# A change to a kernel

A Trainium2 kernel in raw Bass. Each change is traced through the code before it is run; then its result is given, and at the end why.

## The inputs

The reference program's inputs, by name, type and shape:

~~~text
x: float32 [4, 512, 128]
ctx_768: float32 [4, 32, 96]
mask_BxS2_bf1: bool [4, 32]
g_xattn: float32 [2]
g_ffn: float32 [2]
L0_xattn_Wq: float32 [128, 512]
L0_xattn_Wk: float32 [96, 512]
L0_xattn_Wv: float32 [96, 512]
L0_xattn_Wout: float32 [512, 128]
L0_xattn_bout: float32 [128]
L0_ffn_Wg: float32 [128, 8]
L0_ffn_w1: float32 [128, 512]
L0_ffn_w2: float32 [512, 128]
L1_xattn_Wq: float32 [128, 128]
L1_xattn_Wk: float32 [96, 128]
L1_xattn_Wv: float32 [96, 128]
L1_xattn_Wo: float32 [128, 128]
L1_ffn_Wg: float32 [8, 128]
L1_ffn_routing_bias: float32 [8]
L1_ffn_W1: float32 [8, 341, 128]
L1_ffn_W2: float32 [8, 341, 128]
L1_ffn_W3: float32 [8, 128, 341]
L1_ffn_Ws1: float32 [341, 128]
L1_ffn_Ws2: float32 [341, 128]
L1_ffn_Ws3: float32 [128, 341]
~~~

## The kernel

This version passes the check below. Parts that the changes do not touch are left out, as marked.

~~~python
import concourse.bass as bass
from concourse import mybir
from contextlib import ExitStack
ROWS, D = 128, 128
UNITS, TILES = 4, 16
PER_UNIT = TILES // UNITS
UTOK = ROWS * PER_UNIT
KEYS, CTX = 32, 96
HEADS = (8, 16)
HEAD_DIM = (64, 8)
DFF0 = 512
CH0 = DFF0 // ROWS
EXPERTS = 8
HID = D * 2 * 4 // 3
FULL = HID // ROWS
REST = HID - FULL * ROWS
PACK = ROWS // EXPERTS
PACKED = REST // PACK
ENDS = REST - PACKED * PACK
NG = FULL * (1 + EXPERTS) + PACKED + 1
FIRST_GATED = FULL
GATED = NG - FIRST_GATED
CCOLS = 3 * ROWS
PER_LOAD = 3
LOADS = NG // PER_LOAD
# ... lines 26 to 31 left out
LNS = 3 * UNITS
EPS = 1e-5
F32_EPS = 1.1920928955078125e-07
LOWEST_BF16 = -3.3895313892515355e38
def flamingo_kernel(nc, x, ctx_wk0, wv0, wq0t, wo0, wkv1, square_w, small, bout, mask, ff0, ew,
                    gate_scratch, out):
    f32, f32r, bf16 = mybir.dt.float32, mybir.dt.float32r, mybir.dt.bfloat16
    ALU, ACT, AX = mybir.AluOpType, mybir.ActivationFunctionType, mybir.AxisListType
    ctx = ExitStack()
    with ctx:
        def sb(name, shape, dt=f32):
            return ctx.enter_context(nc.sbuf_tensor(name, shape, dt))
        def sem(name):
            return ctx.enter_context(nc.semaphore(name))
        X = sb("X", [ROWS, TILES, D])
# ... lines 47 to 51 left out
        GH = [sb(f"g{i}_hi", [ROWS, UNITS, HEADS[i] * KEYS], f32r) for i in range(2)]
        GL = [sb(f"g{i}_lo", [ROWS, UNITS, HEADS[i] * KEYS], f32r) for i in range(2)]
        VW = [sb(f"vw{i}", [ROWS, UNITS * HEADS[i] // 4, D]) for i in range(2)]
# ... lines 55 to 62 left out
        SC = [arena[:, UTOK * i:UTOK * (i + 1)] for i in range(6)]
        PTS = arena[:, 6 * UTOK:14 * UTOK].rearrange("p (i c n) -> p i c n", i=2, c=4)
# ... lines 65 to 69 left out
        KB = arena[:, 0:UNITS * UTOK].rearrange("p (u n) -> p u n", u=UNITS)
        VB = VW[1][:].rearrange("p (u c) n -> p u (c n)", u=UNITS)
        PT = [PTS[:, t // 4, t % 4].rearrange("p (c n) -> p c n", c=4) for t in range(8)]
        raw = [ew_raw[:, 0], ew_raw[:, 1]] + [arena[:, 6 * UTOK + n * PER_LOAD * CCOLS:6 * UTOK + (n + 1) * PER_LOAD * CCOLS]
                                              for n in range(3)]
        RAW_OF = (0, 1, 0, 2, 3, 4, 1, 0, 2)
# ... lines 76 to 83 left out
        WB_PACKED, WB_LAST = EXPERTS, EXPERTS + 1
# ... lines 85 to 95 left out
        tg = sb("tg", [ROWS, 4])
# ... lines 97 to 102 left out
        mhalf = sb("mhalf", [ROWS, PER_UNIT])
        rs = sb("rs", [ROWS, LNS + 1, PER_UNIT])
        cmat = sb("cmat", [ROWS, ROWS])
        wq1c = sb("wq1c", [ROWS, D])
# ... lines 107 to 109 left out
        ssum = sb("ssum", [ROWS, 6, HEADS[1]])
        srec = sb("srec", [ROWS, 6, HEADS[1]])
        gl = sb("gl", [ROWS, PER_UNIT, EXPERTS])
        gs = sb("gs", [ROWS, PER_UNIT, EXPERTS])
        ge = sb("ge", [ROWS, PER_UNIT, EXPERTS])
        gq = sb("gq", [ROWS, PER_UNIT, EXPERTS])
        gp = sb("gp", [ROWS, PER_UNIT, EXPERTS])
        gt = sb("gt", [ROWS, PER_UNIT, EXPERTS])
        gr = sb("gr", [ROWS, PER_UNIT, EXPERTS])
        gw = sb("gw", [ROWS, PER_UNIT, EXPERTS])
        go = sb("go", [ROWS, PER_UNIT, EXPERTS])
        g4 = sb("g4", [ROWS, 6, PER_UNIT])
        w0 = sb("w0", [ROWS, 2, PER_UNIT])
        BANK = [ctx.enter_context(nc.psum_tensor(f"bank{i}", [ROWS, 512], f32)) for i in range(8)]
        XT, AUX, OT, OB = BANK[0], BANK[1], BANK[6], BANK[7]
        in_k0, in_wq0, in_wo0, in_wv0 = sem("in_k0"), sem("in_wq0"), sem("in_wo0"), sem("in_wv0")
        in_square, in_kv1, in_small = sem("in_square"), sem("in_kv1"), sem("in_small")
        in_x = [sem(f"in_x{u}") for u in range(UNITS)]
        in_ew = [sem(f"in_ew{n}") for n in range(1 + LOADS)]
        raw_rounded, raw_split = sem("raw_rounded"), sem("raw_split")
        consts = sem("consts")
        wq0_c, wq1_c, w_step, cmat_done = sem("wq0_centred"), sem("wq1_centred"), sem("w_step"), sem("cmat_done")
        w1_ps, w1_hi, w1_lo = sem("w1_ps"), sem("w1_hi_done"), sem("w1_lo_done")
        tanh_done, mask_done = sem("tanh_done"), sem("mask_done")
        k0_ps, v0_ps, k0_sb, v0_sb = sem("k0_ps"), sem("v0_ps"), sem("k0_sb"), sem("v0_sb")
        kv1_ps, kv1_done, kvb_done = sem("kv1_ps"), sem("kv1_done"), sem("kvb_done")
        g_ps = [sem(f"g{i}_ps") for i in range(2)]
        g_hi = [sem(f"g{i}_hi_done") for i in range(2)]
        g_lo = [sem(f"g{i}_lo_done") for i in range(2)]
        vw_ps = [sem(f"vw{i}_ps") for i in range(2)]
        vw_sb = [sem(f"vw{i}_sb") for i in range(2)]
# ... lines 141 to 156 left out
        h0_ps, h0_hi, h0_lo = sem("h0_ps"), sem("h0_hi"), sem("h0_lo")
        gate_ps, gate_sb, gate_step = sem("gate_ps"), sem("gate_sb"), sem("gate_step")
        glT_ps, glT_sb, gl_ps, chain = sem("glT_ps"), sem("glT_sb"), sem("gl_ps"), sem("gate_chain")
        top_sub, top_exp = sem("top_sub"), sem("top_exp")
        gate_sub, gate_exped, w1_done = sem("gate_sub"), sem("gate_exp"), sem("w1_done")
        wT_ps, wT_sb, w_out = sem("wT_ps"), sem("wT_sb"), sem("w_out")
        wb_in = [sem(f"wb_in{i}") for i in range(EXPERTS + 2)]
        h_ps, v_ps, silu_done, act_done = sem("h_ps"), sem("v_ps"), sem("silu_done"), sem("act_done")
        act_hi, act_lo = sem("act_hi_done"), sem("act_lo_done")
        act_gated, sum_sb, last_slot = sem("act_gated"), sem("sum_sb"), sem("last_slot_free")
        stored = sem("stored")
        def xt(u):
            return slice(u * UTOK, (u + 1) * UTOK)
        def heads_of(view, n):
            return view.rearrange("p (h j) -> p h j", h=n)
        LAG_EXP, LAG_SUM, LAG_NORM, LAG_PT, LAG_AV, LAG_RES = 1, 1, 2, 3, 4, 5
        STEPS = TILES + LAG_RES
        TAIL_GLT, TAIL_GLT_SB, TAIL_GL, TAIL_EXP, TAIL_WT = 15, 16, 16, 17, 18
        TAIL_GATES = {17: (0, 1, 2), 18: (3, 4, 5, 6, 7)}
        LN_AT, C_AT = 10, 5
        HBANK = BANK[2:5]
        def unit_ends(t):
            return 0 <= t < TILES and t % PER_UNIT == PER_UNIT - 1
        AHEAD, SUM_AT, BACK_AT, RES_AT, EDGE = 3, 2, 1, 4, 5
        UP = BANK[2:6]
        def hbank(j):
            return UP[2 * j % 4]
        def vbank(j):
            return UP[(2 * j + 1) % 4]
        def gates_of(c):
            if c < FULL * (1 + EXPERTS):
                return c // FULL - 1, ROWS
            return (WB_PACKED, ROWS) if c < NG - 1 else (WB_LAST, EXPERTS * ENDS)
        P_STATS, P_AGGR, P_VAR, P_RSTD, P_NORM, P_XT, P_HI, P_LO = 5, 6, 7, 7, 9, 8, 12, 12
        P_GLT, P_GLT_SB, P_GL, P_EXP, P_WT, P_WT_SB = 10, 14, 12, 17, 18, 22
        GATE_STEPS = (15, 16, 16, 17, 17, 18, 19, 20)
        CHAIN = 12
        block = ctx.enter_context(nc.Block())
        @block.sync
        def _(sp):
# ... lines 197 to 215 left out
            def gate_weights(u):
# ... lines 217 to 220 left out
                for n in range(EXPERTS + 2):
# ... lines 222 to 229 left out
                    else:
                        k = PACK if n == WB_PACKED else ENDS
                        sp.dma_start(wb[n][0:EXPERTS * k, :],
                                     gate_scratch[rows, None, :].to_broadcast([EXPERTS, k, UTOK])).then_inc(wb_in[n], 16)
            for u in range(UNITS + 1):
                if u < UNITS:
# ... lines 236 to 241 left out
        def _(pool):
# ... lines 243 to 252 left out
            def inverse_std(q):
                pool.wait_ge(ln_var, q + 1)
                nc.gpsimd.tensor_tensor(rs[:, q, :], ve[:, q % 2, :], mhalf[:], ALU.pow).then_inc(ln_inv, 1)
            def split_low_0(part):
                w = slice(*PLAIN0[part])
                if part == 0:
                    pool.wait_ge(raw_rounded, 1)
                last = nc.gpsimd.tensor_tensor(ff0l[:, w], raw[0][:, w], ff0h[:, w].bitcast(f32), ALU.subtract)
                if part == 3:
                    last.then_inc(raw_split, 1)
            def split_low(n):
                pool.wait_ge(raw_rounded, n + 1)
                c = slice((n - 1) * PER_LOAD, n * PER_LOAD)
                nc.gpsimd.tensor_tensor(ewl[:, c, :],
                                        raw[RAW_OF[n]][:, 0:PER_LOAD * CCOLS].rearrange("p (c n) -> p c n", c=PER_LOAD),
                                        ewh[:, c, :].bitcast(f32), ALU.subtract).then_inc(raw_split, 1)
            def attention(i):
                nh = HEADS[i]
                for s in range(TILES + LAG_NORM):
                    t = s - LAG_NORM
                    if t >= 0:
                        pool.wait_ge(p_rec[i], t + 1)
                        v = heads_of(SC[t % 6][:, 0:nh * KEYS], nh)
                        nc.gpsimd.tensor_tensor(v, v, srec[:, t % 6, 0:nh, None].to_broadcast([ROWS, nh, KEYS]),
                                                ALU.mult).then_inc(p_norm[i], 1)
                    if s < TILES:
                        pool.wait_ge(s_max[i], s + 1)
                        v = heads_of(SC[s % 6][:, 0:nh * KEYS], nh)
                        nc.gpsimd.tensor_tensor(v, v, smax[:, s % 6, 0:nh, None].to_broadcast([ROWS, nh, KEYS]),
                                                ALU.subtract).then_inc(s_sub[i], 1)
                        if s % PER_UNIT == 1 and 2 * i * UNITS + s // PER_UNIT + 2 <= 3 * UNITS:
                            inverse_std(2 * i * UNITS + s // PER_UNIT + 2)
                    if i == 0 and s in (6, 8, 10, 12):
                        split_low_0(s // 2 - 3)
            def spread(dst, n, u):
                nc.gpsimd.tensor_tensor(
                    heads_of(dst[:, u, :], HEADS[1]),
                    kv1[:, n, None, u * KEYS:(u + 1) * KEYS].to_broadcast([D, HEADS[1], KEYS]),
                    hm_sb[:, :, None].to_broadcast([D, HEADS[1], KEYS]), ALU.mult).then_inc(kvb_done, 1)
            pool.wait_ge(in_square, 16)
            nc.gpsimd.tensor_scalar(cmat[:], ident, 1.0 / D, None, ALU.subtract).then_inc(cmat_done, 1)
            inverse_std(0)
            inverse_std(1)
# ... lines 296 to 306 left out
            def experts(u, j0, j1):
                for j in range(j0, j1):
                    c, r = j % NG, j % 3
                    if c >= FIRST_GATED:
# ... lines 311 to 314 left out
                        nc.gpsimd.tensor_tensor(act[0:rows, r, :], act[0:rows, r, :], wb[n][0:rows, :],
                                                ALU.mult).then_inc(act_gated, 1)
                    if j == P_RSTD and not isinstance(u, int):
                        pool.wait_ge(ln_var, u + (3 * UNITS + 2))
                        nc.gpsimd.tensor_tensor(rs[:, LNS, :], ve[:, 0, :], mhalf[:], ALU.pow).then_inc(ln_rstd, 1)
            experts(0, 0, EDGE)
            with pool.Fori(0, UNITS - 1) as u:
# ... lines 322 to 324 left out
        def _(act_e):
            act_e.dma_start(X[:, 0:PER_UNIT, :], x[0]).then_inc(in_x[0], 16)
            act_e.dma_start(wkv1_sb[:], wkv1).then_inc(in_kv1, 16)
            def round_high(n):
                act_e.wait_ge(in_ew[n], 16)
                if n == 0:
                    nc.scalar.activation(ff0h[:, W20:WG0], raw[0][:, W20:WG0], ACT.Copy)
                    nc.scalar.activation(ff0h[:, WG1:], raw[0][:, WG1:FF0COLS], ACT.Copy).then_inc(raw_rounded, 1)
                else:
                    nc.scalar.activation(ewh[:, (n - 1) * PER_LOAD:n * PER_LOAD, :],
                                         raw[RAW_OF[n]][:, 0:PER_LOAD * CCOLS].rearrange("p (c n) -> p c n", c=PER_LOAD),
                                         ACT.Copy).then_inc(raw_rounded, 1)
            def normalise(tiles):
                act_e.wait_ge(ln_rstd, 1)
                for k in tiles:
                    last = nc.scalar.activation(xn[:, 0, k, :], X[:, k, :], ACT.Identity,
                                                scale=rs[:, LNS, k:k + 1], bias=nmr[:, k:k + 1])
                if k == PER_UNIT - 1:
                    last.then_inc(xn_done, 1)
            def centred_high(part):
                act_e.wait_ge(w1_ps, part + 1)
                w = slice(0, DFF0) if part == 0 else slice(WG0, WG0 + EXPERTS)
                nc.scalar.activation(ff0h[:, w], AUX[:, 0:DFF0 if part == 0 else EXPERTS], ACT.Copy).then_inc(w1_hi, 1)
            def transposed_high(q):
                act_e.wait_ge(xt_ps, q + 1)
                nc.scalar.activation(xth[:, xt(q % UNITS)], XT[:], ACT.Copy).then_inc(xt_hi, 1)
            def gate_weights_out(n):
                act_e.wait_ge(wT_ps, n + 1)
                if not isinstance(n, int):
                    act_e.wait_ge(w_out, n * 16)
                nc.scalar.activation(wT, AUX[0:EXPERTS, :], ACT.Copy).then_inc(wT_sb, 1)
            def gate_exp(n):
                act_e.wait_ge(top_sub, n + 1)
                nc.scalar.activation(ge[:], gq[:], ACT.Exp).then_inc(top_exp, 1)
            def gate_logits_out(n):
                act_e.wait_ge(glT_ps, n + 1)
                nc.scalar.activation(glT, AUX[0:EXPERTS, :], ACT.Copy).then_inc(glT_sb, 1)
            def attention(i):
                nh = HEADS[i]
                nch = nh // 4
                for s in range(TILES + LAG_PT):
                    if s < TILES:
                        act_e.wait_ge(s_ps[i], s + 1)
                        if s >= 6:
                            act_e.wait_ge(pt_ps[i], s - 5)
                        nc.scalar.activation(SC[s % 6][:, 0:nh * KEYS], BANK[2 + s % 2][:, 0:nh * KEYS],
                                             ACT.Copy).then_inc(s_sb[i], 1)
                        if s == 2 if i == 0 and s < PER_UNIT else s % PER_UNIT == 1:
                            transposed_high(2 * i * UNITS + s // PER_UNIT + 1)
                    if i == 1 and s < 3:
                        ffn_tail(UNITS - 1, s)
                    t = s - LAG_EXP
                    if 0 <= t < TILES:
                        u, k = divmod(t, PER_UNIT)
                        if k == 0:
                            act_e.wait_ge(ln_inv, 2 * i * UNITS + u + 1)
                        act_e.wait_ge(s_sub[i], t + 1)
                        nc.scalar.activation(SC[t % 6][:, 0:nh * KEYS], SC[t % 6][:, 0:nh * KEYS], ACT.Exp,
                                             scale=rs[:, 2 * i * UNITS + u, k:k + 1]).then_inc(p_exp[i], 1)
                    if i == 1 and s == TILES + LAG_PT - 1:
                        silu_of(0, 0)
                    t = s - LAG_PT
                    if t >= 0:
                        act_e.wait_ge(pt_ps[i], t + 1)
                        if t >= 8:
                            act_e.wait_ge(o_ps[2 * i], t - 7)
                        nc.scalar.activation(PT[t % 8][:, 0:nch, :],
                                             BANK[4 + t % 2][:, 0:nch * ROWS].rearrange("p (c n) -> p c n", c=nch),
                                             ACT.Copy).then_inc(pt_sb[i], 1)
                    if i == 1 and s in (LN_AT, LN_AT + 1):
                        normalise((0, 1) if s == LN_AT else (2, 3))
                    if i == 0:
                        if s in (C_AT + 1, C_AT + 4):
                            centred_high((s - C_AT) // 4)
                        if s in (2, 3):
                            vw0_out(s - 2)
                        if s == 4:
                            act_e.wait_ge(in_small, 48)
                            nc.scalar.activation(tg[:], gains, ACT.Tanh).then_inc(tanh_done, 1)
                        if s in (5, TILES + 1):
                            round_high(s // TILES)
                    if i == 1 and s == TAIL_GLT_SB:
                        gate_logits_out(0)
                    if i == 1 and s == TAIL_EXP:
                        gate_exp(0)
            def silu_of(u, j):
                act_e.wait_ge(h_ps, u * NG + (j + 1))
                nc.scalar.activation(silu[:, j % 3, :], hbank(j)[:], ACT.Silu).then_inc(silu_done, 1)
            def vw0_out(half):
                act_e.wait_ge(vw_ps[0], half + 1)
                nc.scalar.activation(VW[0][:, 4 * half:4 * half + 4, :],
                                     (AUX, BANK[5])[half][:].rearrange("p (c n) -> p c n", c=4),
                                     ACT.Copy).then_inc(vw_sb[0], 1)
            def ffn_tail(u, part):
                if part == 0:
                    act_e.wait_ge(g_ps[1], u + 1)
                    nc.scalar.activation(GH[1][:, u, :], BANK[5][:], ACT.Copy).then_inc(g_hi[1], 1)
                if part == 2:
                    act_e.wait_ge(vw_ps[1], u + 1)
                    nc.scalar.activation(VW[1][:, 4 * u:4 * u + 4, :], BANK[5][:].rearrange("p (c n) -> p c n", c=4),
                                         ACT.Copy).then_inc(vw_sb[1], 1)
                if part == 1:
                    act_e.wait_ge(o_ps[1], u + 1)
                    if u >= 1:
                        act_e.wait_ge(b_ps[1], u)
                    nc.scalar.activation(oT[:], OT[:], ACT.Copy).then_inc(o1_sb, 1)
# ... lines 431 to 437 left out
            for n in range(2):
                nc.scalar.activation(
                    GH[0][:].rearrange("p b (h i j) -> p b h i j", h=4, i=2)[:, :, :, n, :],
                    BANK[6 + n][:].rearrange("p (h b j) -> p b h j", h=4, b=UNITS), ACT.Copy).then_inc(g_hi[0], 1)
            transposed_high(0)
            attention(0)
            for u in range(UNITS):
                for c in range(CH0):
                    g = u * CH0 + c
                    act_e.wait_ge(h0_ps, g + 1)
                    nc.scalar.activation(acth[:, g % 3, :], HBANK[g % 3][:], ACT.Relu).then_inc(h0_hi, 1)
                    if c < 3 and u:
                        ffn_tail(u - 1, c)
                    if c == 2:
                        transposed_high(UNITS + u + 1)
                    if c in (0, 3) and u * 2 + 2 + c // 3 <= LOADS:
                        round_high(u * 2 + 2 + c // 3)
                act_e.wait_ge(gate_sub, u + 1)
                nc.scalar.activation(ge[:], gq[:], ACT.Exp).then_inc(gate_exped, 1)
            attention(1)
            gate_weights_out(0)
            def high(u, j):
                if j % NG < FIRST_GATED:
                    act_e.wait_ge(act_done, u * NG + (j + 1))
                else:
                    act_e.wait_ge(act_gated, u * GATED + (j // NG * GATED + j % NG - FIRST_GATED + 1))
                nc.scalar.activation(acth[:, j % 3, :], act[:, j % 3, :], ACT.Copy).then_inc(act_hi, 1)
            def sum_out(u):
                act_e.wait_ge(o_ps[3], u + 1)
                nc.scalar.activation(acc, OT[:], ACT.Copy).then_inc(sum_sb, 1)
            def experts(u, j0, j1):
                for j in range(j0, j1):
                    if j >= 1:
                        silu_of(u, j)
# ... lines 472 to 494 left out
        def _(dve):
            count = [0]
            def link(ins):
                count[0] += 1
                ins.then_inc(gate_step, 1)
                dve.wait_ge(gate_step, count[0])
            def norm_stats(q):
                s, u = divmod(q, UNITS)
                if s == 0:
                    dve.wait_ge(in_x[u], 16)
                else:
                    dve.wait_ge(x_new[s - 1], u + 1)
                if q >= 2:
                    dve.wait_ge(ln_inv, q - 1)
                for k in range(PER_UNIT):
                    last = nc.vector.bn_stats(stats[:, k, :], X[:, u * PER_UNIT + k, :])
                last.then_inc(ln_step, 1)
            def norm_aggregate(q):
                dve.wait_ge(ln_step, 2 * q + 1)
                for k in range(PER_UNIT):
                    last = nc.vector.bn_aggr(mv[:, q % 2, k, :], stats[:, k, :])
                last.then_inc(ln_step, 1)
            def norm_variance(q):
                dve.wait_ge(ln_step, 2 * q + 2)
                nc.vector.tensor_scalar(ve[:, q % 2, :], mv[:, q % 2, :, 1], EPS, None, ALU.add).then_inc(ln_var, 1)
            def norm_scale():
                dve.wait_ge(ln_inv, LNS + 1)
                nc.vector.scalar_tensor_tensor(nmr[:], mv[:, LNS % 2, :, 0], -1.0, rs[:, LNS, :],
                                               ALU.mult, ALU.mult).then_inc(ln_rstd, 1)
            def centre_wq0():
                dve.wait_ge(in_wq0, 16)
                nc.vector.reduce_sum(wsum0[:], wq0_sb, AX.X).then_inc(w_step, 1)
                dve.wait_ge(w_step, 1)
                nc.vector.scalar_tensor_tensor(wq0_sb, wsum0[:, :, None].to_broadcast([ROWS, 4, D]), -1.0 / D, wq0_sb,
                                               ALU.mult, ALU.add).then_inc(wq0_c, 1)
            def centre_wq1():
                dve.wait_ge(in_square, 16)
                nc.vector.reduce_sum(wsum1[:, 0:1], wq1_sb, AX.X).then_inc(w_step, 1)
                dve.wait_ge(w_step, 2)
                nc.vector.tensor_scalar(wsum1[:, 1:2], wsum1[:, 0:1], 1.0 / D, None, ALU.mult).then_inc(w_step, 1)
                dve.wait_ge(w_step, 3)
                nc.vector.tensor_scalar(wq1c[:], wq1_sb, wsum1[:, 1:2], float(HEAD_DIM[1]) ** -0.5, ALU.subtract,
                                        ALU.mult).then_inc(wq1_c, 1)
            def centred_low(part):
                dve.wait_ge(w1_hi, part + 1)
                w = slice(0, DFF0) if part == 0 else slice(WG0, WG0 + EXPERTS)
                nc.vector.tensor_tensor(ff0l[:, w], AUX[:, 0:DFF0 if part == 0 else EXPERTS], ff0h[:, w].bitcast(f32),
                                        ALU.subtract).then_inc(w1_lo, 1)
            def spread(col, n=EXPERTS):
                return col.to_broadcast([ROWS, PER_UNIT, n])
            def top_two(u, part):
                if part == 0:
                    dve.wait_ge(gate_ps, u + 1)
                    dve.wait_ge(ln_inv, UNITS + u + 1)
                    nc.vector.tensor_tensor(gl[:], AUX[:, 0:PER_UNIT * EXPERTS].rearrange("p (k e) -> p k e", k=PER_UNIT),
                                            spread(rs[:, UNITS + u, :, None]), ALU.mult).then_inc(gate_sb, 1)
                    dve.wait_ge(gate_sb, u + 1)
                    for k in range(PER_UNIT):
                        last = nc.vector.max(gs[:, k, :], gl[:, k, :])
                    link(last)
                    nc.vector.tensor_tensor(gq[:], gs[:], spread(gs[:, :, 0:1]), ALU.subtract).then_inc(gate_sub, 1)
                if part == 1:
                    dve.wait_ge(gate_exped, u + 1)
                    nc.vector.reduce_sum(g4[:, 1, :], ge[:, :, 0:2], AX.X)
                    link(nc.vector.reduce_sum(g4[:, 0, :], ge[:], AX.X))
                    link(nc.vector.reciprocal(g4[:, 2, :], g4[:, 0, :]))
                if part == 2:
                    link(nc.vector.tensor_tensor(g4[:, 3, :], g4[:, 1, :], g4[:, 2, :], ALU.mult))
                    link(nc.vector.tensor_scalar(g4[:, 4, :], g4[:, 3, :], F32_EPS, None, ALU.max))
                if part == 3:
                    link(nc.vector.reciprocal(g4[:, 5, :], g4[:, 4, :]))
                    link(nc.vector.scalar_tensor_tensor(g4[:, 0, :], g4[:, 3, :], tg[:, 2:3], g4[:, 5, :],
                                                        ALU.mult, ALU.mult))
                    link(nc.vector.tensor_tensor(w0[:, u % 2, :], g4[:, 0, :], rs[:, UNITS + u, :], ALU.mult))
            def weighted_residual(u):
                dve.wait_ge(b_ps[1], u + 1)
                for k in range(PER_UNIT):
                    xk = X[:, u * PER_UNIT + k, :]
                    last = nc.vector.scalar_tensor_tensor(xk, OB[:, k * ROWS:(k + 1) * ROWS], w0[:, u % 2, k:k + 1],
                                                          xk, ALU.mult, ALU.add)
                last.then_inc(x_new[1], 1)
            def ffn_tail(u, c):
                if c == 0:
                    dve.wait_ge(g_hi[1], u + 1)
                    nc.vector.tensor_tensor(GL[1][:, u, :], BANK[5][:], GH[1][:, u, :].bitcast(f32),
                                            ALU.subtract).then_inc(g_lo[1], 1)
                top_two(u, 1 + c)
                if c == 2:
                    weighted_residual(u)
            def transposed_low(q):
                dve.wait_ge(xt_hi, q + 1)
                nc.vector.tensor_tensor(xtl[:, xt(q % UNITS)], XT[:], xth[:, xt(q % UNITS)].bitcast(f32),
                                        ALU.subtract).then_inc(xt_lo, 1)
            def attention(i):
                nh = HEADS[i]
                for s in range(STEPS):
                    q = 2 * i * UNITS + s // PER_UNIT + 1
                    norm_here = s < TILES and s % PER_UNIT == 1 and q + 1 <= 3 * UNITS
                    if s < TILES:
                        dve.wait_ge(s_sb[i], s + 1)
                        if i == 1 and s < 6:
                            dve.wait_ge(p_norm[0], TILES)
                        nc.vector.reduce_max(smax[:, s % 6, 0:nh], heads_of(SC[s % 6][:, 0:nh * KEYS], nh),
                                             AX.X).then_inc(s_max[i], 1)
                    if norm_here:
                        norm_aggregate(q + 1)
                    if i == 1 and s == LN_AT:
                        norm_scale()
                    t = s - LAG_SUM
                    if 0 <= t < TILES:
                        dve.wait_ge(p_exp[i], t + 1)
                        nc.vector.reduce_sum(ssum[:, t % 6, 0:nh], heads_of(SC[t % 6][:, 0:nh * KEYS], nh),
                                             AX.X).then_inc(p_sum[i], 1)
                    if norm_here:
                        norm_variance(q + 1)
                    if 0 <= t < TILES:
                        dve.wait_ge(p_sum[i], t + 1)
                        nc.vector.reciprocal(srec[:, t % 6, 0:nh], ssum[:, t % 6, 0:nh]).then_inc(p_rec[i], 1)
                    if s < TILES and s % PER_UNIT == 2:
                        transposed_low(q)
                    if i == 0 and s in (C_AT + 1, C_AT + 4):
                        centred_low((s - C_AT) // 4)
                    if i == 1 and s < 3:
                        ffn_tail(UNITS - 1, s)
                    if i == 1 and s == STEPS - 1:
                        dve.wait_ge(pt_ps[1], TILES)
                        activation(0, 0)
                    t = s - LAG_RES
                    if unit_ends(t):
                        residual(2 * i, t // PER_UNIT)
                    if s < TILES and s % PER_UNIT == 0 and q + 1 <= 3 * UNITS:
                        norm_stats(q + 1)
                    if i == 1:
                        for part in TAIL_GATES.get(s, ()):
                            top_four(0, part)
            def top_four(n, part):
                def linked(ins, at):
                    ins.then_inc(chain, 1)
                    dve.wait_ge(chain, n * CHAIN + at)
# ... lines 634 to 642 left out
                if part == 2:
                    linked(nc.vector.tensor_tensor(gq[:], gl[:], spread(gs[:, :, 0:1]), ALU.subtract), 3)
                    nc.vector.tensor_tensor(gt[:], gl[:], spread(gs[:, :, 3:4]), ALU.is_gt).then_inc(top_sub, 1)
                    dve.wait_ge(top_sub, n + 1)
                if part == 3:
# ... lines 648 to 661 left out
                if part == 7:
                    linked(nc.vector.reciprocal(g4[:, 2, :], g4[:, 1, :]), 12)
                    if not isinstance(n, int):
                        dve.wait_ge(wT_ps, n)
                    nc.vector.tensor_tensor(gw[:], gp[:], spread(g4[:, 2, :, None]), ALU.mult).then_inc(w1_done, 1)
            def residual(s, u):
                xu = X[:, u * PER_UNIT:(u + 1) * PER_UNIT, :]
                dve.wait_ge(o_ps[s], (u + 1) * PER_UNIT)
                dve.wait_ge(tanh_done, 1)
                nc.vector.scalar_tensor_tensor(xu, BANK[6 + u % 2][:].rearrange("p (k d) -> p k d", k=PER_UNIT),
                                               tg[:, s // 2:s // 2 + 1], xu, ALU.mult, ALU.add).then_inc(x_new[s], 1)
            def activation(u, j):
                dve.wait_ge(v_ps, u * NG + (j + 1))
                dve.wait_ge(silu_done, u * NG + (j + 1))
                nc.vector.tensor_tensor(act[:, j % 3, :], silu[:, j % 3, :], vbank(j)[:],
                                        ALU.mult).then_inc(act_done, 1)
            centre_wq0()
            for q in (0, 1):
# ... lines 680 to 683 left out
            for n in range(2):
# ... lines 685 to 687 left out
                nc.vector.tensor_tensor(v, BANK[6 + n][:].rearrange("p (h b j) -> p b h j", h=4, b=UNITS), w,
                                        ALU.subtract).then_inc(g_lo[0], 1)
            transposed_low(0)
            dve.wait_ge(v0_ps, 1)
# ... lines 692 to 694 left out
            dve.wait_ge(consts, 8)
            nc.vector.tensor_scalar(mask_b[0:1, :], mask_i[:], 1.0, -LOWEST_BF16, ALU.subtract,
                                    ALU.mult).then_inc(mask_done, 1)
            norm_stats(UNITS + 2)
            for u in range(UNITS):
                for c in range(CH0):
                    g = u * CH0 + c
                    dve.wait_ge(h0_hi, g + 1)
                    nc.vector.scalar_tensor_tensor(actl[:, g % 3, :], HBANK[g % 3][:], 0.0,
                                                   acth[:, g % 3, :].bitcast(f32), ALU.max,
                                                   ALU.subtract).then_inc(h0_lo, 1)
                    if c == 0:
                        norm_aggregate(UNITS + u + 2)
                    if c < 3 and u:
                        ffn_tail(u - 1, c)
                    if c == 0:
                        norm_variance(UNITS + u + 2)
                    if c == 2:
                        transposed_low(UNITS + u + 1)
                        top_two(u, 0)
                    if c == CH0 - 1 and u < UNITS - 1:
                        norm_stats(UNITS + u + 3)
            attention(1)
            def prepare(n, j):
                if j == P_STATS:
                    dve.wait_ge(x_new[2], UNITS)
                    for k in range(PER_UNIT):
                        last = nc.vector.bn_stats(stats[:, k, :], X[:, bass.ds(n * PER_UNIT + k, 1), :])
                    last.then_inc(ln_step, 1)
                if j == P_AGGR:
                    for k in range(PER_UNIT):
                        last = nc.vector.bn_aggr(mv[:, 0, k, :], stats[:, k, :])
                    last.then_inc(ln_step, 1)
                if j == P_VAR:
                    dve.wait_ge(ln_step, n * 2 + (6 * UNITS + 2))
                    nc.vector.tensor_scalar(ve[:, 0, :], mv[:, 0, :, 1], EPS, None, ALU.add).then_inc(ln_var, 1)
                if j in (P_NORM, P_NORM + 1):
                    dve.wait_ge(ln_rstd, n + 1)
# ... lines 733 to 738 left out
                if j == P_LO:
                    dve.wait_ge(xt_hi, n + (3 * UNITS + 1))
                    xs = bass.ds(n * UTOK, UTOK)
                    nc.vector.tensor_tensor(xtl[:, xs], XT[:], xth[:, xs].bitcast(f32), ALU.subtract).then_inc(xt_lo, 1)
                for part, at in enumerate(GATE_STEPS):
                    if j == at:
                        top_four(n, part)
            def expert_residual(u):
                dve.wait_ge(b_ps[3], u + 1)
                xu = X[:, bass.ds(u * PER_UNIT, PER_UNIT), :]
                nc.vector.scalar_tensor_tensor(xu, OB[:].rearrange("p (k d) -> p k d", k=PER_UNIT), tg[:, 3:4], xu,
                                               ALU.mult, ALU.add).then_inc(x_new[3], 1)
            def experts(u, j0, j1):
                for j in range(j0, j1):
# ... lines 753 to 764 left out
            def low(u, j):
                dve.wait_ge(act_hi, u * NG + (j + 1))
                nc.vector.tensor_tensor(actl[:, j % 3, :], act[:, j % 3, :], acth[:, j % 3, :].bitcast(f32),
                                        ALU.subtract).then_inc(act_lo, 1)
            experts(0, 0, EDGE)
            with dve.Fori(0, UNITS - 1) as u:
# ... lines 771 to 775 left out
        def _(pe):
            def product(out_, hi_lo, moving):
                (h, l), (mh, ml) = hi_lo, moving
                nc.tensor.matmul(out_, h, mh, start=True, stop=False)
                nc.tensor.matmul(out_, h, ml, start=False, stop=False)
                return nc.tensor.matmul(out_, l, mh, start=False, stop=True)
# ... lines 782 to 795 left out
            def transpose_back(u):
                pe.wait_ge(o1_sb, u + 1)
                if u >= 1:
                    pe.wait_ge(x_new[1], u)
                else:
                    pe.wait_ge(x_new[0], UNITS)
                for k in range(PER_UNIT):
                    last = nc.tensor.transpose(OB[:, k * ROWS:(k + 1) * ROWS], oT[:, k * ROWS:(k + 1) * ROWS],
                                               ident)
                last.then_inc(b_ps[1], 1)
            def attention(i, begin_next):
                nh = HEADS[i]
                nch, cols = nh // 4, nh * KEYS
                for s in range(TILES + LAG_AV):
                    if s < TILES:
                        u = s // PER_UNIT
                        if s % PER_UNIT == 0:
                            pe.wait_ge(xt_lo, 2 * i * UNITS + u + 1)
                            if i == 1:
                                pe.wait_ge(g_lo[1], u + 1)
                        if s >= 2:
                            pe.wait_ge(s_sb[i], s - 1)
                        tok = slice(s * ROWS, (s + 1) * ROWS)
                        bank = BANK[2 + s % 2][:, 0:cols]
                        nc.tensor.matmul(bank, xth[:, tok], GH[i][:, u, :], start=True, stop=False)
                        nc.tensor.matmul(bank, xth[:, tok], GL[i][:, u, :], start=False, stop=False)
                        last = nc.tensor.matmul(bank, xtl[:, tok], GH[i][:, u, :], start=False, stop=(i == 0))
                        if i == 1:
                            last = nc.tensor.matmul(
                                bank, first_row[:],
                                mask_b[:, u * KEYS:(u + 1) * KEYS].rearrange("p (h j) -> p h j", h=1).to_broadcast([ROWS, nh, KEYS]),
                                start=False, stop=True)
                        last.then_inc(s_ps[i], 1)
                    t = s - LAG_PT
                    if t in (0, 1):
                        pe.wait_ge(vw_sb[i], t + 1 if i == 0 else UNITS)
                    if 0 <= t < TILES:
                        pe.wait_ge(p_norm[i], t + 1)
                        if t >= 2:
                            pe.wait_ge(pt_sb[i], t - 1)
                        for c in range(nch):
                            last = nc.tensor.transpose(BANK[4 + t % 2][:, c * ROWS:(c + 1) * ROWS],
                                                       SC[t % 6][:, c * ROWS:(c + 1) * ROWS], ident)
                        last.then_inc(pt_ps[i], 1)
                    t = s - LAG_AV
                    if 0 <= t < TILES:
                        u, k = divmod(t, PER_UNIT)
                        pe.wait_ge(pt_sb[i], t + 1)
                        if k == 0 and u >= 2:
                            pe.wait_ge(x_new[2 * i], u - 1)
                        elif t == 0 and i == 1:
                            pe.wait_ge(x_new[1], UNITS)
                        o = BANK[6 + u % 2][:, k * ROWS:(k + 1) * ROWS]
                        for c in range(nch):
                            last = nc.tensor.matmul(o, PT[t % 8][:, c, :], VW[i][:, u * nch + c, :],
                                                    start=(c == 0), stop=(c == nch - 1))
                        last.then_inc(o_ps[2 * i], 1)
                    begin_next(s)
                    if s < TILES and (s == 1 if i == 0 and s < PER_UNIT else s % PER_UNIT == 0):
                        transpose_x(2 * i * UNITS + s // PER_UNIT + 1)
            def make_kv0(w, bank, done):
                for h in range(4):
                    last = nc.tensor.matmul(bank[:, h * ROWS:(h + 1) * ROWS], w[0:CTX, h * ROWS:(h + 1) * ROWS],
                                            ctx_sb, start=True, stop=True)
                last.then_inc(done, 1)
# ... lines 861 to 907 left out
                product(HBANK[g % 3][:], (ff0h[:, w], ff0l[:, w]), (xth[:, xt(u)], xtl[:, xt(u)])).then_inc(h0_ps, 1)
            def down0(g):
                u, c = divmod(g, CH0)
                pe.wait_ge(h0_lo, g + 1)
                if c == 0:
                    if u >= 1:
                        pe.wait_ge(o1_sb, u)
                    else:
                        pe.wait_ge(x_new[0], UNITS)
                w = slice(W20 + c * D, W20 + (c + 1) * D)
                nc.tensor.matmul(OT[:], ff0h[:, w], acth[:, g % 3, :], start=(c == 0), stop=False)
                nc.tensor.matmul(OT[:], ff0h[:, w], actl[:, g % 3, :], start=False, stop=False)
                return nc.tensor.matmul(OT[:], ff0l[:, w], acth[:, g % 3, :], start=False, stop=(c == CH0 - 1))
            def gate_logits(u):
                if u >= 1:
                    pe.wait_ge(gate_sb, u)
                w = slice(WG0, WG0 + EXPERTS)
                for k in range(PER_UNIT):
                    tok = slice(u * UTOK + k * ROWS, u * UTOK + (k + 1) * ROWS)
                    last = product(AUX[:, k * EXPERTS:(k + 1) * EXPERTS], (xth[:, tok], xtl[:, tok]),
                                   (ff0h[:, w], ff0l[:, w]))
                last.then_inc(gate_ps, 1)
            def make_g1(u):
                pe.wait_ge(kvb_done, 2 * u + 1)
                if u >= 1:
                    pe.wait_ge(vw_sb[1], u)
                if u == 0:
                    pe.wait_ge(wq1_c, 1)
                nc.tensor.matmul(BANK[5][:], wq1c[:], KB[:, u, :], start=True, stop=True).then_inc(g_ps[1], 1)
            def make_vw1(u):
                pe.wait_ge(kvb_done, 2 * u + 2)
                pe.wait_ge(g_lo[1], u + 1)
                for c in range(4):
                    last = nc.tensor.matmul(BANK[5][:, c * ROWS:(c + 1) * ROWS], VB[:, u, c * ROWS:(c + 1) * ROWS],
                                            wo1_sb, start=True, stop=True)
                last.then_inc(vw_ps[1], 1)
            def centre_w1(part):
                if part == 0:
                    pe.wait_ge(in_ew[0], 16)
                    pe.wait_ge(cmat_done, 1)
                    pe.wait_ge(vw_sb[0], 1)
                else:
                    pe.wait_ge(w1_lo, 1)
                w = slice(0, DFF0) if part == 0 else slice(WG0, WG0 + EXPERTS)
                nc.tensor.matmul(AUX[:, 0:DFF0 if part == 0 else EXPERTS], cmat[:], raw[0][:, w], start=True,
                                 stop=True).then_inc(w1_ps, 1)
            def begin_ffn(s):
                if s in (1, 2):
                    make_vw0(s - 1)
                if s in (C_AT, C_AT + 3):
                    centre_w1((s - C_AT) // 3)
                if s >= TILES + LAG_AV - 3:
                    up0(s - (TILES + LAG_AV - 3))
# ... lines 961 to 1014 left out
            def experts(u, j0, j1, last_up):
                for j in range(j0, j1):
                    if j + AHEAD <= last_up:
                        up(u, j + AHEAD)
                    if j == NG + BACK_AT:
                        back(u)
                    down(u, j)
                    if not isinstance(u, int):
                        prepare(u + 1, j)
            def back(u):
                pe.wait_ge(sum_sb, u + 1)
                pe.wait_ge(x_new[2], UNITS)
                for k in range(PER_UNIT):
                    last = nc.tensor.transpose(OB[:, k * ROWS:(k + 1) * ROWS], acc[:, k * ROWS:(k + 1) * ROWS], ident)
                last.then_inc(b_ps[3], 1)
            def gate_logits_t(n):
                w = slice(WG1, FF0COLS)
                xs = bass.ds(n * UTOK, UTOK)
                pe.wait_ge(xt_lo, n + (3 * UNITS + 1))
                product(AUX[:], (ff0h[:, w], ff0l[:, w]), (xth[:, xs], xtl[:, xs])).then_inc(glT_ps, 1)
            def gate_logits_back(n):
                for k in range(PER_UNIT):
                    last = nc.tensor.transpose(XT[:, k * EXPERTS:(k + 1) * EXPERTS],
                                               glT[:, k * ROWS:(k + 1) * ROWS], square_sb[0:EXPERTS, 0:EXPERTS])
                last.then_inc(gl_ps, 1)
            def gate_weights_t(n):
                pe.wait_ge(w1_done, n + 1)
                for k in range(PER_UNIT):
                    last = nc.tensor.transpose(AUX[0:EXPERTS, k * ROWS:(k + 1) * ROWS], gw[:, k, :], ident)
                last.then_inc(wT_ps, 1)
            def prepare(n, j):
                if j == P_XT:
                    pe.wait_ge(xn_done, n + 1)
                    for k in range(PER_UNIT):
                        last = nc.tensor.transpose(XT[:, k * ROWS:(k + 1) * ROWS], xn[:, 0, k, :], ident)
                    last.then_inc(xt_ps, 1)
                if j == P_GLT:
                    gate_logits_t(n)
                if j == P_GL:
                    gate_logits_back(n)
                if j == P_WT:
                    gate_weights_t(n)
# ... lines 1057 to 1079 left out
def kernel(**inputs):
# ... lines 1081 to 1084 left out
    def rows(w, n):
        out = np.zeros((n * ROWS, w.shape[1]), w.dtype)
        out[:w.shape[0]] = w
        return out.reshape(n, ROWS, w.shape[1]).transpose(1, 0, 2).reshape(ROWS, -1)
# ... lines 1089 to 1096 left out
    def hidden_rows(shared, routed):
        w = np.concatenate([shared[None], routed])
        w = np.concatenate([w, np.zeros((1 + EXPERTS, 1, D), w.dtype)], axis=1)
        return w[idx[..., 0], idx[..., 1]]
# ... lines 1101 to 1123 left out
    args = {k: nc.dram_tensor(k + "_dram", v.shape, mybir.dt.from_np(v.dtype), kind="ExternalInput").ap()
            for k, v in arrays.items()}
    scratch = nc.dram_tensor("gate_scratch", (UNITS * EXPERTS, UTOK), mybir.dt.float32, kind="Internal").ap()
    out = nc.dram_tensor("out_dram", (UNITS, ROWS, PER_UNIT, D), mybir.dt.float32, kind="ExternalOutput").ap()
# ... lines 1128 to 1132 left out
~~~

## The check

Each version is built for the chip and then run in the instruction-level simulator with its race detector on. The run must end, and the outputs must be finite and agree with the reference within bounds. A version can fail by a data race, a semaphore race, a deadlock, NaN or inf, wrong values, a read of memory that it has not written, or a refusal by the build. The simulator fills memory that was never written with NaN and refuses most reads of bytes that still belong to an earlier tile.

## Change 1, to the kernel above

~~~diff
--- before.py
+++ after.py
@@ -122,6 +122,9 @@
         w0 = sb("w0", [ROWS, 2, PER_UNIT])
         BANK = [ctx.enter_context(nc.psum_tensor(f"bank{i}", [ROWS, 512], f32)) for i in range(8)]
         XT, AUX, OT, OB = BANK[0], BANK[1], BANK[6], BANK[7]
+        fl, fs = (AUX[:, n * PER_UNIT * EXPERTS:(n + 1) * PER_UNIT * EXPERTS].rearrange("p (k e) -> p k e", k=PER_UNIT)
+                  for n in (1, 2))
+        f4 = AUX[:, 3 * PER_UNIT * EXPERTS:3 * PER_UNIT * EXPERTS + 4 * PER_UNIT].rearrange("p (i k) -> p i k", i=4)
         in_k0, in_wq0, in_wo0, in_wv0 = sem("in_k0"), sem("in_wq0"), sem("in_wo0"), sem("in_wv0")
         in_square, in_kv1, in_small = sem("in_square"), sem("in_kv1"), sem("in_small")
         in_x = [sem(f"in_x{u}") for u in range(UNITS)]
@@ -546,26 +549,27 @@
                 if part == 0:
                     dve.wait_ge(gate_ps, u + 1)
                     dve.wait_ge(ln_inv, UNITS + u + 1)
-                    nc.vector.tensor_tensor(gl[:], AUX[:, 0:PER_UNIT * EXPERTS].rearrange("p (k e) -> p k e", k=PER_UNIT),
+                    nc.vector.tensor_tensor(fl, AUX[:, 0:PER_UNIT * EXPERTS].rearrange("p (k e) -> p k e", k=PER_UNIT),
                                             spread(rs[:, UNITS + u, :, None]), ALU.mult).then_inc(gate_sb, 1)
                     dve.wait_ge(gate_sb, u + 1)
                     for k in range(PER_UNIT):
-                        last = nc.vector.max(gs[:, k, :], gl[:, k, :])
+                        last = nc.vector.max(fs[:, k, :], fl[:, k, :])
                     link(last)
-                    nc.vector.tensor_tensor(gq[:], gs[:], spread(gs[:, :, 0:1]), ALU.subtract).then_inc(gate_sub, 1)
+                    link(nc.vector.tensor_copy(g4[:, 0, :], fs[:, :, 0]))
+                    nc.vector.tensor_tensor(gq[:], fs, spread(g4[:, 0, :, None]), ALU.subtract).then_inc(gate_sub, 1)
                 if part == 1:
                     dve.wait_ge(gate_exped, u + 1)
-                    nc.vector.reduce_sum(g4[:, 1, :], ge[:, :, 0:2], AX.X)
-                    link(nc.vector.reduce_sum(g4[:, 0, :], ge[:], AX.X))
-                    link(nc.vector.reciprocal(g4[:, 2, :], g4[:, 0, :]))
+                    nc.vector.reduce_sum(f4[:, 1, :], ge[:, :, 0:2], AX.X)
+                    link(nc.vector.reduce_sum(f4[:, 0, :], ge[:], AX.X))
+                    link(nc.vector.reciprocal(g4[:, 2, :], f4[:, 0, :]))
                 if part == 2:
-                    link(nc.vector.tensor_tensor(g4[:, 3, :], g4[:, 1, :], g4[:, 2, :], ALU.mult))
-                    link(nc.vector.tensor_scalar(g4[:, 4, :], g4[:, 3, :], F32_EPS, None, ALU.max))
+                    link(nc.vector.tensor_tensor(f4[:, 2, :], f4[:, 1, :], g4[:, 2, :], ALU.mult))
+                    link(nc.vector.tensor_scalar(f4[:, 3, :], f4[:, 2, :], F32_EPS, None, ALU.max))
                 if part == 3:
-                    link(nc.vector.reciprocal(g4[:, 5, :], g4[:, 4, :]))
-                    link(nc.vector.scalar_tensor_tensor(g4[:, 0, :], g4[:, 3, :], tg[:, 2:3], g4[:, 5, :],
+                    link(nc.vector.reciprocal(g4[:, 5, :], f4[:, 3, :]))
+                    link(nc.vector.scalar_tensor_tensor(f4[:, 0, :], f4[:, 2, :], tg[:, 2:3], g4[:, 5, :],
                                                         ALU.mult, ALU.mult))
-                    link(nc.vector.tensor_tensor(w0[:, u % 2, :], g4[:, 0, :], rs[:, UNITS + u, :], ALU.mult))
+                    link(nc.vector.tensor_tensor(w0[:, u % 2, :], f4[:, 0, :], rs[:, UNITS + u, :], ALU.mult))
             def weighted_residual(u):
                 dve.wait_ge(b_ps[1], u + 1)
                 for k in range(PER_UNIT):
~~~

### Trace

1. The diff, hunk by hunk.
 - Hunk 1 adds three views of `AUX` (`BANK[1]`): `fl` = columns 32:64, `fs` = columns 64:96 and `f4` = columns 96:112 as four rows of 4 fp32. No new memory and no semaphore.
 - Hunk 2, `top_two` part 0: `gl` becomes `fl`, `gs` becomes `fs`. A linked `tensor_copy` of `fs[:, :, 0]` into `g4[:, 0, :]` is added, and `gq` is computed from `fs` and `g4[:, 0]`.
 - Part 1: both sums go to `f4` rows 1 and 0, and the reciprocal stays in `g4` row 2.
 - Part 2: the product goes to `f4` row 2, the maximum to `f4` row 3.
 - Part 3: reciprocal into `g4` row 5, weighted product into `f4` row 0, then `w0`.

2. Bounds. PER_UNIT = 4 and EXPERTS = 8, so one block is 32 columns. `fl` is 32..63, `fs` 64..95 and `f4` 96..111, all inside the 512-column bank. `gate_logits` writes `AUX[:, k * EXPERTS:(k + 1) * EXPERTS]`, which is columns 0..31. No bytes coincide.

3. Operand legality. The Trainium skill (PSUM page) allows one PSUM tensor input per VectorE instruction and 4-byte writes. `fl` op: `AUX` with `rs` in SBUF. `gq` op: `fs` in PSUM with `g4` in SBUF, which is what the added copy is for. Part 2: `f4[:, 1]` with `g4[:, 2]`. Part 3: `f4[:, 2]` with `g4[:, 5]` and scalar `tg`; `w0` takes `f4[:, 0]` with `rs`. Each has one PSUM tensor, and all are fp32. The refusal suspicion closes here.

4. Same-engine order. Is every new value waited for? `fl` carries `gate_sb` and `dve.wait_ge(gate_sb, u + 1)` follows. The last `max` is linked and DVE is in order, so the four are done. The copy is linked before the `gq` op. In part 1, `f4` row 1 precedes the linked row 0. Rows 2, 3 and 0 are linked as before. `link` counts itself: 1 becomes 2 links per part 0, and `count[0]` follows. No printed line outside `link` waits on `gate_step`.

5. Are rows reused too early? For u=1, `ffn_tail(0, 2)` runs `top_two(0, 3)` before `top_two(1, 0)`, so the last reads of `g4` and `f4` for unit 0 precede the new `g4[:, 0]` copy. That order is program order on DVE with linked producers. ScalarE reads only `gq` and writes `ge`, both in SBUF and unchanged.

6. `start=True` from the PE: does it destroy `fl`, `fs` or `f4`? The skill's PSUM page says only the bits are cleared, the data stays, and VectorE writes and reads ignore the bits. Values are therefore safe against an interleaved `gate_logits`.

7. The bank itself: which engines use `AUX` while DVE now holds it longer? Before the change DVE's last access per unit was the `gl` op, which increments `gate_sb`, and PE waits `pe.wait_ge(gate_sb, u)` at `gate_logits(u)`. That pair covered the whole DVE use of the bank. Now `gate_sb` is incremented by the first of many `AUX` accesses. After it come four `max`, the copy, the `gq` op, and one unit later parts 1, 2 and 3. The same skill page says TensorE writing and VectorE accessing one bank and quadrant together is a collision even on disjoint columns.

8. Trip for u=1. DVE at unit 0, c=2: `transposed_low(5)` gives `xt_lo` 6, then the `fl` op gives `gate_sb` 1. `gate_logits(1)` needs only `gate_sb` >= 1 plus the `xt` data of unit 1, already there. By its own waits it may write `AUX` during `max`, `tensor_copy` and `gq` of unit 0, or during `ffn_tail(0, 0..2)` in unit 1.

9. Could other PE waits earlier in its queue hold it back? For it to come after part 3 of unit u-1, PE must have waited for a DVE signal behind it: `x_new[1]` or the next `xt_lo`. For u=3: `x_new[1]` >= 3 is awaited in `transpose_back(3)`, which needs `o1_sb` 4. That needs `down0(15)`, which needs `h0_lo` 16, which DVE gives at c=3, behind its wait `gate_ps` >= 4. Putting `gate_logits(3)` there would deadlock. `xt_lo` >= 9 is the wait of `attention(1)` at s=0, after the FFN. So nothing printed places `gate_logits(3)` after `top_two(2, 3)`; `h0_lo` 15 is signalled before that part.

10. Could it lie wholly between part 0 and part 1 instead? That needs PE to have passed a signal after `gq` (such as `h0_lo` 12, in `down0(11)`), and DVE to wait for something PE issues after `gate_logits(3)`, such as `make_g1(2)` through `g_ps[1]` and `g_hi[1]`. The FFN loop that orders `down0`, `up0`, `gate_logits` and `make_g1` is left out, and `up0` is partly left out. A safe slot exists but is narrow: after `down0(4u-1)` and before `make_g1(u-1)`. The wait `pe.wait_ge(gate_sb, u)` would be redundant in that slot, since `h0_lo` 4u already implies `gate_sb` u, which leans towards another position.

11. The tail. Unit 3's parts 1 to 3 run in `attention(1)` at s = 0, 1, 2. The next `AUX` writer is `gate_logits_t(0)`, at TAIL_GLT = 15. By then PE has waited on `p_norm[1]` for late tiles, which rests on DVE's `p_rec` well after s=2. This end is ordered.

12. The start. `top_two(0, 0)` waits `gate_ps` 1. Earlier `AUX` users (`vw0_out`, `centred_low`) come before it and are ordered through PE, which waits for `vw_sb[0]` and `w1_lo` before it signals `gate_ps`. The first write of each of `fl`, `fs` and `f4` precedes its first read, so no unwritten memory is read.

13. Weighing. Arithmetic, legality, same-engine waits and values hold, and there is no new wait across engines that could hang. The weak place is the release: `gate_sb` frees the bank for PE at the first access while DVE keeps using it through part 3 of the next unit. A hidden queue placement could still rescue it. The forecast is a conflict on PSUM bank `AUX` between `gate_logits(u)` and the `fs`/`f4` accesses for unit u-1, reported as a data race, with moderate confidence.

Verdict before the run: it fails with a data race (chance of passing: 33 in 100).

### Result

The version failed with a data race.

~~~text
PsumBankConflict: PSUM bank conflict (core 0): PE WRITE(bank1) and the earlier DVE WRITE(bank1) both use PSUM bank 1, partitions 0-31, and nothing orders them: the earlier instruction is DVE instruction #155 and engine PE is only synchronized with DVE instructions through #153.
Prior Instruction I-1515 : DVE TensorReduce out=[dt.float32@bank1_set+96:[[512, 128], [1, 4]]] in=[dt.float32@ge_set:[[32, 128], [8, 4], [1, 8]]] op=AluOpType.add axis=AxisListType.X  update:S[gate_step]++1
Current Instruction I-2754 :  PE Matmult wait:S[gate_sb]>=1 out=[dt.float32@bank1_set:[[512, 128], [1, 8]]] in=[dt.float32r@ff0h_set+1024:[[1160, 128], [1, 8]], dt.float32r@xt_hi_set+512:[[2048, 128], [1, 128]]] start_tensor_calc=True stop_tensor_calc=False tile_size=(128, 128) tile_position=(0, 0) 
~~~

## Trying a fix

Steps 7 and 8 found it: I-2754 is `gate_logits(1)` behind `gate_sb` >= 1, and I-1515, DVE #155, is unit 0's `f4` row 0 sum, past #153. PE must wait for part 3's last link: nine `gate_step` links per unit keep every PSUM view.

~~~diff
--- before.py
+++ after.py
@@ -925,5 +925,5 @@
             def gate_logits(u):
                 if u >= 1:
-                    pe.wait_ge(gate_sb, u)
+                    pe.wait_ge(gate_step, 9 * u)
                 w = slice(WG0, WG0 + EXPERTS)
                 for k in range(PER_UNIT):
~~~

Parts 0 to 3 link 2, 2, 2 and 3 times, so 9 * u covers the `w0` read of `f4` for unit u-1, and the next link follows `gate_ps` u + 1. The risk is a deadlock: DVE reaches part 3 only after `up0(4 * u + 2)` and `down0(4 * u - 1)`, whose places before `gate_logits(u)` are left out. Synchronization past the `g_lo[1]` operation makes that order likely, so a pass is expected. Chance of passing: 77 in 100.

The patched version passed the check.

The pass bears out the missing order and shows that `gate_logits(u)` can wait for 9 * u links without deadlock; the patched version was not run on a chip. It cures the fault: the ninth link is the `w0` product, DVE's final access to the bank for a unit. It gives up overlap of `gate_logits(u)` with parts 1 to 3 of unit u-1. The forecast guessed at left-out PE order. Alternatively, `gate_sb` could move to that product, with the product's own link and part 0's own wait replaced; that was not run, and any left-out wait on `gate_sb` would have to be checked first.

## Why change 1 failed

The rule goes by bank and 32-partition quadrant, as step 7 read it: TensorE writing while VectorE uses the same bank and quadrant raises PSUM_COLLISION, disjoint columns included, so a chip would be harmed whenever the two overlap. Before the change the `gl` product was DVE's single touch of `AUX` per unit in `top_two`, so `pe.wait_ge(gate_sb, u)` covered all of it.

The trace in hindsight. Steps 7 and 8 decided it: the release comes at the first of many accesses, and later parts run in the next unit.

Step 13 is false in part: "the `fs`/`f4` accesses for unit u-1". For the reported pair PE was already synchronized with the `max`, copy and `gq` instructions of unit 0, which come earlier in DVE's order, so only `f4` accesses were exposed there. Other units were not reported.

Step 6 is right about the bits, but its conclusion "Values are therefore safe against an interleaved `gate_logits`" goes too far: if the two accesses overlap in time, a colliding VectorE read can return wrong data and a colliding VectorE write can be dropped.

Step 10 rested on left-out lines. The result settles its doubt for unit 1: `gate_logits(1)` is not in the narrow slot, since a placement ahead of `make_g1(0)` would have ordered it before part 1.

Recounted and right: columns 32, 64 and 96 to 111, `xt_lo` 6, and two links in part 0. No second fault appeared.

To carry over. When scratch values move into a PSUM bank that another engine refills, check that every access to any column of it in the same quadrants, including accesses deferred to a later loop trip, is ordered against the refill, either by the semaphore count that frees the bank or by another chain of waits.
